# A change to a kernel

A Trainium2 kernel in raw Bass. Each change is traced through the code before it is run; then its result is given, and at the end why.

## The inputs

From the reference program:

~~~python
kernel_name = 'mk_seq_preln_d1_jaxref_r8_f338ad'
_drawn_inputs = setup_inputs
def setup_inputs(seed: int=0):
    np.random.seed(seed)
    _w = jnp.asarray
    def _L0_attn_setup():
        import jax, jax.numpy as jnp
        import numpy as np
        B, S, E, H, D = (4, 256, 128, 16, 64)
        def _large_negative_number(dtype):
            return jnp.asarray(-0.7 * jnp.finfo(dtype).max, dtype=dtype)
        key = jax.random.key(seed)
        k1, k2, k3 = jax.random.split(key, 3)
        x = jax.random.normal(k1, (B, S, E), dtype=jnp.float32)
        qkv_w = jax.random.normal(k2, (E, H, 3 * D), dtype=jnp.float32) * (1.0 / np.sqrt(E))
        qkv_b = jnp.zeros((H, 3 * D), dtype=jnp.float32)
        out_w = jax.random.normal(k3, (H, D, E), dtype=jnp.float32) * (1.0 / np.sqrt(H * D))
        out_b = jnp.zeros((E,), dtype=jnp.float32)
        return {'x': x, 'qkv_w': qkv_w, 'qkv_b': qkv_b, 'out_w': out_w, 'out_b': out_b}
    _L0_attn_in = _L0_attn_setup()
    def _L0_ffn_setup():
        import jax, jax.numpy as jnp
        import numpy as np
        TOP_K = 2
        def _ffn(x, gw, uw, dw):
            return jax.nn.silu(x @ gw.T) * (x @ uw.T) @ dw.T
        key = jax.random.key(seed)
        ks = jax.random.split(key, 8)
        w = lambda k, shape: jax.random.normal(k, shape, jnp.float32) * 0.02
        return dict(x=jax.random.normal(ks[0], (4, 256, 128), jnp.float32), gate_w=w(ks[1], (8, 128)), expert_gate=w(ks[2], (8, 352, 128)), expert_up=w(ks[3], (8, 352, 128)), expert_down=w(ks[4], (8, 128, 352)), shared_gate=w(ks[5], (352, 128)), shared_up=w(ks[6], (352, 128)), shared_down=w(ks[7], (128, 352)))
    _L0_ffn_in = _L0_ffn_setup()
    _d = {'L0_attn_x': _L0_attn_in['x'], 'L0_attn_qkv_w': _L0_attn_in['qkv_w'], 'L0_attn_qkv_b': _L0_attn_in['qkv_b'], 'L0_attn_out_w': _L0_attn_in['out_w'], 'L0_attn_out_b': _L0_attn_in['out_b'], 'L0_ffn_gate_w': _L0_ffn_in['gate_w'], 'L0_ffn_expert_gate': _L0_ffn_in['expert_gate'], 'L0_ffn_expert_up': _L0_ffn_in['expert_up'], 'L0_ffn_expert_down': _L0_ffn_in['expert_down'], 'L0_ffn_shared_gate': _L0_ffn_in['shared_gate'], 'L0_ffn_shared_up': _L0_ffn_in['shared_up'], 'L0_ffn_shared_down': _L0_ffn_in['shared_down']}
    _x0 = _d['L0_attn_x']
    _d['L0_attn_x'] = jax.random.normal(jax.random.fold_in(jax.random.key(seed), 1), (1, 2048, 128), dtype=_x0.dtype)
    del _x0
    return _d
def setup_inputs(seed=0):
    import zlib
    import numpy as np
    out = dict(_drawn_inputs(seed))
    spreads = {'L0_attn_qkv_b': (0.0, 0.1), 'L0_attn_out_b': (0.0, 0.1)}
    factors = {'L0_ffn_gate_w': 8.0,
     'L0_ffn_expert_gate': 8.0,
     'L0_ffn_expert_up': 8.0,
     'L0_ffn_expert_down': 8.0,
     'L0_ffn_shared_gate': 5.962,
     'L0_ffn_shared_up': 5.923,
     'L0_ffn_shared_down': 5.963}
    for name, (base, spread) in spreads.items():
        noise = np.random.default_rng([zlib.crc32(name.encode()), seed]).standard_normal(out[name].shape)
        drawn = base * np.exp(spread * noise) if base else spread * noise
        out[name] = jnp.asarray(drawn.astype(out[name].dtype))
    for name, factor in factors.items():
        out[name] = (out[name] * factor).astype(out[name].dtype)
    return out
~~~

## The kernel

This version passes the check below. Parts that the changes do not touch are left out, as marked.

~~~python
from contextlib import ExitStack
import concourse.bass as bass
from concourse import mybir
F32, F32R = mybir.dt.float32, mybir.dt.float32r
F16, BF16, U32 = mybir.dt.float16, mybir.dt.bfloat16, mybir.dt.uint32
ALU, ACT = mybir.AluOpType, mybir.ActivationFunctionType
AX_X = mybir.AxisListType.X
P = 128
T = 2048
BLK = 512
NB = T // BLK
NT = T // P
H, D = 16, 64
PAIRS = H // 2
VW = 2 * D + 1
GROUPS = [(b, p) for b in range(NB) for p in range(2 * (b + 1))]
NG = len(GROUPS)
PRING, STRING, BGRING = 4, 2, 2
LAG = 3
EPS = 1e-5
# ... lines 21 to 23 left out
EXPERTS = 8
# ... lines 25 to 46 left out
def background(s, first, last):
    slots = [[] for _ in range(NG)]
    if not (last and s == 1):
        for k in range(4):
            slots[k].append(("qk", k))
            slots[V_SLOTS[k]].append(("v", k))
        chunks = [("max", t, c) for t in range(NT) for c in range((t + 4) // 4)]
        share = [0.6 if ends_block(n) else 1.0 for n in range(MAX_FROM, MAX_TO)]
        room, n = 0.0, MAX_FROM - 1
        for task in chunks:
# ... lines 57 to 72 left out
PROLOGUE = sum((s for s in background(1, False, False)), [])
PROLOGUE = [t for t in PROLOGUE if not t[0].startswith("att")]
# ... lines 75 to 78 left out
BG_TOTAL = len(PROLOGUE) + N_FIRST + N_LOOP * (PAIRS - 2) + N_LAST + len(TAIL)
assert N_LOOP % BGRING == 0
def bg_base(i, first):
    return len(PROLOGUE) if first else (i - 1) * N_LOOP + (len(PROLOGUE) + N_FIRST)
def bg_bank(k_static):
    return k_static % BGRING
def wait(eng, sem, value):
    if not isinstance(value, int) or value > 0:
        eng.wait_ge(sem, value)
def layer_kernel(nc, x_t, qkv_w, qk_bias_in, v_bias, out_w, out_bias, gate_w_t, ffn_w, out_t):
    ctx = ExitStack()
    with ctx:
        def sb(name, shape, dtype):
            return ctx.enter_context(nc.sbuf_tensor(name, shape, dtype))
        def psum(name, shape, dtype):
            return ctx.enter_context(nc.psum_tensor(name, shape, dtype))
        def sem(name):
            return ctx.enter_context(nc.semaphore(name))
        res = sb("res", [P, T], F32)
        xn = sb("xn", [P, T], F32)
        xn_hi = sb("xn_hi", [P, T], F32R)
        xn_lo = sb("xn_lo", [P, T], F32R)
        q_hihi = [sb(f"q_hihi{s}", [P, T], F32R) for s in range(2)]
        k_lohi = [sb(f"k_lohi{s}", [P, T], F32R) for s in range(2)]
        q_lo_shift = [sb(f"q_lo_shift{s}", [P, T], F32R) for s in range(2)]
        k_hi_one = [sb(f"k_hi_one{s}", [P, T], F32R) for s in range(2)]
        v_parts = [sb(f"v_parts{s}", [P, NT, VW], F16) for s in range(2)]
        v32 = sb("v32", [P, 2, 4, D], F32)
        prob = sb("prob", [P, PRING, 2 * BLK], F32)
        p_hi = sb("p_hi", [P, PRING, 2 * BLK], F16)
        p_lo = sb("p_lo", [P, PRING, 2 * BLK], F16)
# ... lines 110 to 115 stand in the diff
        pv_sum = sb("pv_sum", [P, 4, D], F32)
        att32 = sb("att32", [P, BLK], F32)
        rden = sb("rden", [P, 4, 1], F32)
        att_hi = sb("att_hi", [P, BLK], F32R)
        att_lo = sb("att_lo", [P, BLK], F32R)
        w_raw = [sb(f"w_raw{s}", [P, 3 * D], F32) for s in range(2)]
        w_hi = [sb(f"w_hi{s}", [P, 2 * D], F32R) for s in range(2)]
        w_lo = [sb(f"w_lo{s}", [P, 2 * D], F32R) for s in range(2)]
        qk_bias = [sb(f"qk_bias{s}", [P, 1], F32) for s in range(2)]
        vb = [sb(f"vb{s}", [P, D], F32) for s in range(2)]
# ... lines 126 to 128 left out
        obias = sb("obias", [P, 1], F32)
        ones_mean = sb("ones_mean", [P, P], F32)
        ident = sb("ident", [P, P], F32)
        ident_bf = sb("ident_bf", [P, P], BF16)
        mask_rows = sb("mask_rows", [P, P], BF16)
        mask_cols = sb("mask_cols", [P, P], BF16)
        eps = sb("eps", [P, 1], F32)
        p_bias = sb("p_bias", [P, 1], F32)
        gate_w = sb("gate_w", [P, EXPERTS], F32)
        lg = sb("lg", [P, NT, EXPERTS], F32)
        lg_max = sb("lg_max", [P, NT, 1], F32)
        pr = sb("pr", [P, NT, EXPERTS], F32)
        pr_sum = sb("pr_sum", [P, NT, 1], F32)
        top = sb("top", [P, NT, 8], F32)
        top_at = sb("top_at", [P, NT, 8], U32)
        top_atf = sb("top_atf", [P, NT, 2], F32)
        top_w = sb("top_w", [P, NT, 2], F32)
        wsum = sb("wsum", [P, NT, 1], F32)
        iota8 = sb("iota8", [P, 1, EXPERTS], F32)
        hot = sb("hot", [P, 2, NT, EXPERTS], F32)
        comb = sb("comb", [P, NT, EXPERTS], F32)
        xw32 = sb("xw32", [P, 2, BLK], F32)
        e_raw = [sb(f"e_raw{s}", [P, 3 * FC * P], F32) for s in range(2)]
# ... lines 152 to 158 stand in the diff
        e_hi, e_lo = k_hi_one, q_lo_shift
        xw_hi, xw_lo = q_hihi, k_lohi
        w_tok = attn[:, :, :].rearrange("p a b -> p (a b)")
        comb_t = w_tok[0:EXPERTS, :]
        comb_dram = nc.dram_tensor("comb_dram", [EXPERTS, T], F32, kind="Internal").ap()
        st = psum("st", [P, STRING, 2, BLK], F32)
        bg = psum("bg", [P, BGRING, BLK], F32)
# ... lines 166 to 180 stand in the diff
        lo_dve, lo_pool = sem("lo_dve"), sem("lo_pool")
        p_used, rden_ready, pv_drained, attn_ready = sem("p_used"), sem("rden_ready"), sem("pv_drained"), sem("attn_ready")
        evac_self = sem("evac_self")
        bg_ready, bg_drained = sem("bg_ready"), sem("bg_drained")
        qk_hi_ready, k_dup_landed = sem("qk_hi_ready"), sem("k_dup_landed")
        q_dup_landed = [sem(f"q_dup_landed{b}") for b in range(NB)]
        q_lo_ready, k_lo_ready = sem("q_lo_ready"), sem("k_lo_ready")
        v_hi_ready, v_lo_ready = sem("v_hi_ready"), sem("v_lo_ready")
        neg_max_ready, shift_landed = sem("neg_max_ready"), sem("shift_landed")
        att_hi_ready, att_lo_ready = sem("att_hi_ready"), sem("att_lo_ready")
        logits_ready, router_max, router, router_exp, comb_ready = sem("logits_ready"), sem("router_max"), sem("router"), sem("router_exp"), sem("comb_ready")
        comb_t_ready, comb_t_copied, comb_stored = sem("comb_t_ready"), sem("comb_t_copied"), sem("comb_stored")
        e_landed = [sem(f"e_landed{s}") for s in range(2)]
        w_tok_landed, xw_ready, xw_hi_ready, xw_lo_ready = sem("w_tok_landed"), sem("xw_ready"), sem("xw_hi_ready"), sem("xw_lo_ready")
        e_hi_ready, e_lo_ready = sem("e_hi_ready"), sem("e_lo_ready")
# ... lines 196 to 202 stand in the diff
            if sub_on_pool(n):
                return lo_pool, G_head * pool_per_head + sum(sub_on_pool(k) for k in range(n + 1))
            return lo_dve, G_head * dve_per_head + sum(not sub_on_pool(k) for k in range(n + 1))
        def columns(n):
            b, p = GROUPS[n]
            return (256 if p == 2 * b + 1 else 0), BLK
        def blk(b):
            return slice(b * BLK, (b + 1) * BLK)
        def tile(t):
            return slice(t * P, (t + 1) * P)
# ... lines 213 to 221 left out
        def passes(eng, body):
            body(0, 1, True, False)
            with eng.Fori(0, 3) as j:
                body(j * 2 + 1, 0, False, False)
                body(j * 2 + 2, 1, False, False)
            body(7, 0, False, False)
            body(8, 1, False, True)
        block = ctx.enter_context(nc.Block())
# ... lines 230 to 236 stand in the diff
                hs = bass.ds(h, 1)
                sp.dma_start(w_raw[s][:], qkv_w[:, hs, :].rearrange("e h d -> e (h d)")).then_inc(head_w_landed[s], 16)
                sp.dma_start(qk_bias[s][:], qk_bias_in[hs, :, :].rearrange("o p c -> (o p) c")).then_inc(head_w_landed[s], 16)
                sp.dma_start(vb[s][:], v_bias[hs, :].broadcast_to([P, D])).then_inc(head_w_landed[s], 16)
            def dup_and_shift(h, s, shift_count):
                for b in range(NB):
                    sp.wait_ge(qk_hi_ready, h * NB + b + 1)
                    sp.dma_start(q_hihi[s][D:P, blk(b)].bitcast(F32), q_hihi[s][0:D, blk(b)].bitcast(F32)
                                 ).then_inc(q_dup_landed[b], 16)
                sp.dma_start(k_hi_one[s][0:D, :].bitcast(F32), k_lohi[s][D:P, :].bitcast(F32)).then_inc(k_dup_landed, 16)
                sp.wait_ge(bg_drained, shift_count)
                sp.dma_start(q_lo_shift[s][D:D + 1, :].bitcast(F32),
                             shift_row[:, :].bitcast(F32)).then_inc(shift_landed, 16)
            head_weights(0, 0)
            head_weights(1, 1)
            dup_and_shift(0, 0, len(PROLOGUE))
            def body(i, first, last):
                base = bg_base(i, first)
                for s in range(2):
                    h = i * 2 + s
                    tasks = sum(background(s, first, last), [])
                    sp.wait_ge(st_ready, h * NG + 1)
                    if s == 0:
                        wait(sp, wo_lo_ready, i)
                        sp.dma_start(wo_raw[:], out_w[bass.ds(i * P, P), :]).then_inc(wo_landed, 16)
                    if not last:
                        head_weights(h + 2, s)
                    if not (last and s == 1):
                        dup_and_shift(h + 1, 1 - s, base + tasks.index(("shift",)) + 1)
                    base = base + len(tasks)
            pairs(sp, body)
            def expert_weights(p, s, expert):
                sp.dma_start(e_raw[s][:], ffn_w[bass.ds(expert, 1), :, :].rearrange("o p w -> (o p) w")
# ... lines 270 to 272 left out
            sp.wait_ge(comb_t_copied, 4)
            sp.dma_start(comb_dram, comb_t).then_inc(comb_stored, 16)
            sp.wait_ge(comb_stored, 16)
            def body(p, s, first, last):
                if last:
                    return
                if not first:
                    sp.wait_ge(xw_ready, p * NB)
                sp.dma_start(w_tok[:], comb_dram[bass.ds(p, 1), :].broadcast_to([P, T])
# ... lines 282 to 284 left out
                sp.wait_ge(e_hi_ready, p + 1)
                sp.wait_ge(e_lo_ready, p + 1)
                expert_weights(p + 2, s, p + 1)
            passes(sp, body)
            for b in range(NB):
                done = (out_copied_act, out_copied_dve)[b % 2]
                sp.wait_ge(done, b // 2 + 1)
                sp.dma_start(out_t[:, blk(b)], xn[:, blk(b)]).then_inc(out_stored, 16)
            sp.wait_ge(out_stored, 16 * NB)
# ... lines 294 to 309 stand in the diff
                                    pattern=[[1, P]], channel_multiplier=-1).then_inc(consts, 1)
            for s in range(2):
                nc.gpsimd.memset(v_parts[s][:, :, D:D + 1], 1.0).then_inc(consts, 1)
            nc.gpsimd.memset(row_max[:], -3.0e38).then_inc(consts, 1)
            nc.gpsimd.iota(iota8[:, 0, :], pattern=[[1, EXPERTS]], base=0, channel_multiplier=0,
                           allow_small_or_imprecise_dtypes=True).then_inc(consts, 1)
            def v_low(h, s, q):
                pool.wait_ge(v_hi_ready, h * 4 + q + 1)
                nc.gpsimd.tensor_tensor(v_quad(s, q, D + 1, VW), v32[:, q % 2], v_quad(s, q, 0, D),
                                        ALU.subtract).then_inc(v_lo_ready, 1)
            def background_task(task, k, h, s, pair):
                if task[0] == "qk":
                    b = task[1]
                    pool.wait_ge(qk_hi_ready, h * NB + b + 1)
                    nc.gpsimd.tensor_tensor(q_lo_shift[s][0:D, blk(b)], qk32[0:D, b % 2], q_hihi[s][0:D, blk(b)],
                                            ALU.subtract).then_inc(q_lo_ready, 1)
                elif task[0] == "v":
                    v_low(h, s, task[1])
                elif task[0] == "att_t":
                    pool.wait_ge(att_hi_ready, pair * NB + task[1] + 1)
                    nc.gpsimd.tensor_tensor(att_lo[:], att32[:], att_hi[:], ALU.subtract).then_inc(att_lo_ready, 1)
            for task in PROLOGUE:
                background_task(task, None, 0, 0, None)
            def p_low(h, n):
# ... lines 334 to 337 left out
                a = prob[:, ring].rearrange("p (k c) -> p k c", k=2)[:, :, lo:hi]
                b = p_hi[:, ring].rearrange("p (k c) -> p k c", k=2)[:, :, lo:hi]
                o = p_lo[:, ring].rearrange("p (k c) -> p k c", k=2)[:, :, lo:hi]
                nc.gpsimd.tensor_tensor(o, a, b, ALU.subtract).then_inc(lo_pool, 1)
            def normalise(h, s, n):
# ... lines 343 to 345 left out
                nc.gpsimd.tensor_tensor(pv_sum[:], pv32[:, :, 0:D], pv32[:, :, D + 1:VW], ALU.add
                                        ).then_inc(evac_self, 1)
                pool.wait_ge(evac_self, B + 1)
                nc.gpsimd.tensor_tensor(attn[:, 4 * b:4 * b + 4, s * D:(s + 1) * D], pv_sum[:],
                                        rden[:].broadcast_to([P, 4, D]), ALU.mult).then_inc(attn_ready, 1)
            def body(i, first, last):
                for s in range(2):
                    h = i * 2 + s
                    slots = background(s, first, last)
                    for n in range(NG):
# ... lines 356 to 361 left out
                        if sub_on_pool(n):
                            p_low(h, n)
                        for task in slots[n - 1] if n else []:
                            if task[0] in ("att_t", "qk"):
                                background_task(task, None, h + 1, 1 - s, i if s else i - 1)
            pairs(pool, body)
            normalise(H - 1, 1, NG - 1)
# ... lines 369 to 381 stand in the diff
            def split_head_weights(h, s, landed):
                act.wait_ge(head_w_landed[s], landed)
                nc.scalar.copy(w_hi[s][:], w_raw[s][:, 0:2 * D]).then_inc(w_hi_ready, 1)
            def background_task(task, k, bank, h, s):
                if task[0] == "qk":
                    b = task[1]
                    act.wait_ge(bg_drained, k + 1)
                    nc.scalar.copy(q_hihi[s][0:D, blk(b)], qk32[0:D, b % 2])
                    nc.scalar.copy(k_lohi[s][D:P, blk(b)], qk32[D:P, b % 2]).then_inc(qk_hi_ready, 1)
                elif task[0] == "v":
                    q = task[1]
                    act.wait_ge(bg_drained, k + 1)
                    nc.scalar.copy(v_quad(s, q, 0, D), v32[:, q % 2]).then_inc(v_hi_ready, 1)
# ... lines 395 to 397 left out
            def exps(h, n):
                G = h * NG + n
                lo, hi = columns(n)
                act.wait_ge(st_ready, G + 1)
                wait(act, p_used, G - PRING + 1)
                src = st[:, n % STRING, :, lo:hi]
                o32 = prob[:, n % PRING].rearrange("p (k c) -> p k c", k=2)[:, :, lo:hi]
# ... lines 405 to 412 stand in the diff
                background_task(task, k, bg_bank(k), 0, 0)
            def body(i, first, last):
                base, at = bg_base(i, first), bg_base(0 if first else 1, first)
                late = None
                for s in range(2):
                    h = i * 2 + s
                    slots = background(s, first, last)
                    for n in range(NG):
                        exps(h, n)
                        for task in slots[n]:
                            if task[0] == "att_t":
                                late = (task, base, bg_bank(at), h + 1, 1 - s)
                            else:
                                background_task(task, base, bg_bank(at), h + 1, 1 - s)
                            base, at = base + 1, at + 1
# ... lines 428 to 430 left out
                        if n == 10 and not last:
                            split_head_weights(h + 2, s, (i + 2) * 48)
                        if n == 10 and s == 0:
                            act.wait_ge(wo_landed, i * 16 + 16)
                            wait(act, bg_drained, base)
# ... lines 436 to 439 left out
            layer_norm(1)
            act.wait_ge(router, 1)
            nc.scalar.activation(pr[:], lg[:], ACT.Exp).then_inc(router_exp, 1)
            for b in range(NB):
                act.wait_ge(comb_t_ready, 1)
                nc.scalar.copy(comb_t[:, blk(b)], mean_bank[b][0:EXPERTS, :]).then_inc(comb_t_copied, 1)
# ... lines 446 to 453 left out
            def body(p, s, first, last):
                for q in range(STEPS):
# ... lines 456 to 465 left out
                    if 3 <= q < 3 + NB:
                        b = q - 3
                        act.wait_ge(xw_ready, p * NB + b + 1)
                        nc.scalar.copy(xw_hi[1 - s][:, blk(b)], xw32[:, b % 2]).then_inc(xw_hi_ready, 1)
            def e_count(p, s):
                return (p + 1) * 8 + 16 if s == 0 else (p + 2) * 8
            passes(act, body)
            hidden_hi(9 * STEPS - 1, STEPS - 1)
            for b in (0, 2):
                act.wait_ge(down_done, 8 * STEPS + FC * (b + 1))
# ... lines 476 to 496 stand in the diff
                                        ).then_inc(w_lo_ready, 1)
            def background_task(task, k, bank, h, s, maxes, att):
                dve.wait_ge(bg_ready, k + 1)
                if task[0] == "qk":
                    b = task[1]
                    wait(dve, q_lo_ready, h * NB + b - 1)
                    wait(dve, k_lo_ready, h * NB + b - 1)
                    nc.vector.tensor_scalar(qk32[:, b % 2], bg[:, bank], qk_bias[s][:, 0:1], None, ALU.add
                                            ).then_inc(bg_drained, 1)
                elif task[0] == "v":
                    q = task[1]
                    wait(dve, v_lo_ready, h * 4 + q - 1)
                    nc.vector.tensor_tensor(v32[:, q % 2], bg[:, bank].rearrange("p (r c) -> p r c", r=4)[:, :, D:P],
                                            vb[s][:].unsqueeze(1).broadcast_to([P, 4, D]), ALU.add
                                            ).then_inc(bg_drained, 1)
                elif task[0] == "max":
                    t, c = task[1:]
                    nc.vector.tensor_reduce(row_max[:, t, c:c + 1], bg[:, bank, 0:max_width(t, c)], AX_X,
                                            ALU.max).then_inc(bg_drained, 1)
                    if (t, c) == (NT - 1, NB - 1):
# ... lines 517 to 519 left out
                elif task[0] == "shift":
                    wait(dve, shift_landed, h * 16)
                    nc.vector.tensor_copy(shift_row[:], bg[0:NT, bank, 0:P]).then_inc(bg_drained, 1)
                elif task[0] == "att_t":
                    wait(dve, att_lo_ready, att * NB + task[1])
                    nc.vector.tensor_copy(att32[:], bg[:, bank]).then_inc(bg_drained, 1)
                elif task[0] == "att_y":
                    b = task[1]
                    nc.vector.tensor_tensor(res[:, blk(b)], res[:, blk(b)], bg[:, bank], ALU.add
                                            ).then_inc(bg_drained, 1)
            def p_low(h, n, k):
# ... lines 531 to 535 left out
                low = nc.vector.tensor_tensor(p_lo[:, ring, cols], prob[:, ring, cols], p_hi[:, ring, cols],
                                              ALU.subtract)
                if k == 1:
                    low.then_inc(lo_dve, 1)
            def key_low(h, s, b):
                dve.wait_ge(qk_hi_ready, h * NB + b + 1)
                nc.vector.tensor_tensor(k_lohi[s][0:D, blk(b)], qk32[D:P, b % 2], k_lohi[s][D:P, blk(b)],
                                        ALU.subtract).then_inc(k_lo_ready, 1)
            def evacuate(h, n, s):
                b = GROUPS[n][0]
                B = h * NB + b
                wait(dve, attn_ready, B)
                dve.wait_ge(p_used, h * NG + n + 1)
# ... lines 549 to 558 stand in the diff
            dve.wait_ge(res_ready, 1)
            split_head_weights(0, 0)
            split_head_weights(1, 1)
            for k, task in enumerate(PROLOGUE):
                background_task(task, k, bg_bank(k), 0, 0, None, None)
                if task[0] == "qk":
                    key_low(0, 0, task[1])
            def body(i, first, last):
                base, at = bg_base(i, first), bg_base(0 if first else 1, first)
                for s in range(2):
                    h = i * 2 + s
                    slots = background(s, first, last)
                    for n in range(NG):
                        m = (n - LAG - 1) % NG
                        if ends_block(m) and not (first and s == 0 and m > n):
                            evacuate(h if m < n else h - 1, m, s if m < n else 1 - s)
                        m = (n - 1) % NG
# ... lines 576 to 578 left out
                        for item in spread(units, slots[n]):
# ... lines 580 to 582 left out
                            background_task(item, base, bg_bank(at), h + 1, 1 - s, None, i if s else i - 1)
                            base, at = base + 1, at + 1
                        for task in slots[n - 1] if n else []:
                            if task[0] == "qk":
                                key_low(h + 1, 1 - s, task[1])
                        if n == 10 and not last:
                            split_head_weights(h + 2, s)
                        if n == 10 and s == 0:
                            dve.wait_ge(wo_hi_ready, i + 1)
                            nc.vector.tensor_tensor(wo_lo[:], wo_raw[:], wo_hi[:], ALU.subtract
# ... lines 593 to 599 left out
            layer_norm(1)
# ... lines 601 to 606 left out
            logits = st[:, 0, 0, 0:NT * EXPERTS].rearrange("p (t e) -> p t e", e=EXPERTS)
            nc.vector.tensor_reduce(lg_max[:, :, 0], logits, AX_X, ALU.max).then_inc(router_max, 1)
            dve.wait_ge(router_max, 1)
            own(nc.vector.tensor_tensor(lg[:], logits, lg_max[:].broadcast_to([P, NT, EXPERTS]), ALU.subtract))
            dve.wait_ge(router_exp, 1)
            own(nc.vector.tensor_reduce(pr_sum[:, :, 0], pr[:], AX_X, ALU.add))
            own(nc.vector.reciprocal(pr_sum[:], pr_sum[:]))
            own(nc.vector.tensor_tensor(pr[:], pr[:], pr_sum[:].broadcast_to([P, NT, EXPERTS]), ALU.mult))
            for t in range(NT):
                last_max = nc.vector.max(top[:, t, :], pr[:, t, :])
            own(last_max)
            for t in range(NT):
# ... lines 619 to 621 left out
            own(nc.vector.scalar_tensor_tensor(out=wsum[:, :, 0], in0=top[:, :, 0], scalar=1e-20, in1=top[:, :, 1],
                                               op0=ALU.add, op1=ALU.add))
            own(nc.vector.reciprocal(wsum[:], wsum[:]))
            own(nc.vector.tensor_tensor(top_w[:], top[:, :, 0:2], wsum[:].broadcast_to([P, NT, 2]), ALU.mult))
            for r in range(2):
                own(nc.vector.tensor_tensor(hot[:, r], iota8[:].broadcast_to([P, NT, EXPERTS]),
                                            top_atf[:, :, r:r + 1].broadcast_to([P, NT, EXPERTS]), ALU.is_equal))
                own(nc.vector.tensor_tensor(hot[:, r], hot[:, r],
                                            top_w[:, :, r:r + 1].broadcast_to([P, NT, EXPERTS]), ALU.mult))
            nc.vector.tensor_tensor(comb[:], hot[:, 0], hot[:, 1], ALU.add).then_inc(comb_ready, 1)
            def expert_lo(p, s):
                dve.wait_ge(e_hi_ready, p + 1)
                nc.vector.tensor_tensor(e_lo[s][:, 0:3 * FC * P], e_raw[s][:], e_hi[s][:, 0:3 * FC * P],
                                        ALU.subtract).then_inc(e_lo_ready, 1)
            def hidden_lo(Q, q):
                dve.wait_ge(h_hi_ready, Q + 1)
                nc.vector.tensor_tensor(h_lo[:, q % HRING], h32[q % HRING], h_hi[:, q % HRING],
                                        ALU.subtract).then_inc(h_lo_ready, 1)
            def weighted_input(p, b):
# ... lines 641 to 643 left out
                nc.vector.tensor_tensor(xw32[:, b % 2], xn[:, blk(b)], w_tok[:, blk(b)], ALU.mult
                                        ).then_inc(xw_ready, 1)
            def weighted_lo(p, s, b):
                dve.wait_ge(xw_hi_ready, p * NB + b + 1)
                nc.vector.tensor_tensor(xw_lo[s][:, blk(b)], xw32[:, b % 2], xw_hi[s][:, blk(b)], ALU.subtract
                                        ).then_inc(xw_lo_ready, 1)
            expert_lo(0, 1)
            def body(p, s, first, last):
                for q in range(STEPS):
                    Q = p * STEPS + q
                    dve.wait_ge(silu_done, Q + 1)
                    nc.vector.tensor_tensor(h32[q % HRING], silu[q % HRING], st[:, q % 2, 1, :], ALU.mult
# ... lines 656 to 668 left out
            for b in (1, 3):
                dve.wait_ge(down_done, 8 * STEPS + FC * (b + 1))
                nc.vector.tensor_copy(xn[:, blk(b)], y_bank[b]).then_inc(out_copied_dve, 1)
        @block.tensor
        def _(pe):
            def mm3(out, w_hi_ap, w_lo_ap, x_hi_ap, x_lo_ap, start, stop, skip=False):
                nc.tensor.matmul(out, w_hi_ap, x_hi_ap, start=start, stop=False, skip_group_check=skip)
                nc.tensor.matmul(out, w_hi_ap, x_lo_ap, start=False, stop=False, skip_group_check=skip)
                return nc.tensor.matmul(out, w_lo_ap, x_hi_ap, start=False, stop=stop, skip_group_check=skip)
# ... lines 678 to 690 stand in the diff
                    b = task[1]
                    if b == 0:
                        pe.wait_ge(w_lo_ready, h + 1)
                    mm3(bg[:, bank], w_hi[s][:], w_lo[s][:], xn_hi[:, blk(b)], xn_lo[:, blk(b)], True, True
                        ).then_inc(bg_ready, 1)
                elif task[0] == "v":
                    for r in range(4):
                        mm = nc.tensor.matmul(bg[:, bank, tile(r)], xn[:, tile(4 * task[1] + r)],
                                              w_raw[s][:, D:3 * D], start=True, stop=True)
                    mm.then_inc(bg_ready, 1)
                elif task[0] == "max":
# ... lines 702 to 708 left out
                    mm = nc.tensor.matmul(bg[:, bank, 0:wide], q_hihi[s][:, tile(t)],
                                          k_lohi[s][:, c * BLK:c * BLK + wide], start=True, stop=not diagonal)
                    if diagonal:
                        mm = nc.tensor.matmul(bg[:, bank, width - P:width], ident_bf[:], mask_rows[:],
                                              start=False, stop=True)
                    mm.then_inc(bg_ready, 1)
                elif task[0] == "shift":
                    pe.wait_ge(neg_max_ready, h + 1)
                    nc.tensor.transpose(bg[0:NT, bank, 0:P], neg_max[:], ident[:]).then_inc(bg_ready, 1)
                elif task[0] == "att_t":
                    b = task[1]
                    pe.wait_ge(attn_ready, (pair * 2 + 1) * NB + b + 1)
                    for r in range(4):
                        mm = nc.tensor.transpose(bg[:, bank, tile(r)], attn[:, 4 * b + r, :], ident[:])
                    mm.then_inc(bg_ready, 1)
                elif task[0] == "att_y":
                    pe.wait_ge(wo_lo_ready, pair + 1)
                    pe.wait_ge(att_lo_ready, pair * NB + task[1] + 1)
                    mm3(bg[:, bank], wo_hi[:], wo_lo[:], att_hi[:], att_lo[:], True, True).then_inc(bg_ready, 1)
            def scores(h, s, n, k):
# ... lines 729 to 742 left out
                mm = nc.tensor.matmul(out, k_hi_one[s][0:D + 1, tile(kt)], q_lo_shift[s][0:D + 1, q],
                                      start=False, stop=not diagonal)
                if diagonal:
                    j = kt - 4 * b
                    mm = nc.tensor.matmul(st[:, n % STRING, k, tile(j)], ident_bf[:], mask_cols[:],
                                          start=False, stop=True)
                if k == 1:
                    mm.then_inc(st_ready, 1)
            def p_times_v(h, s, n, k):
# ... lines 752 to 758 left out
                kt = 2 * p + k
                for j in range(max(0, kt - 4 * b), 4):
                    out = pv4[:, j // 2, j % 2, :]
                    cols = slice(k * BLK + j * P, k * BLK + (j + 1) * P)
                    nc.tensor.matmul(out, p_hi[:, n % PRING, cols], v_parts[s][:, kt, :],
                                     start=(kt == 0 and j % 2 == 0), stop=False, skip_group_check=True)
                    mm = nc.tensor.matmul(out[:, 0:D + 1], p_lo[:, n % PRING, cols], v_parts[s][:, kt, 0:D + 1],
# ... lines 766 to 775 stand in the diff
                base, at = bg_base(i, first), bg_base(0 if first else 1, first)
                for s in range(2):
                    h = i * 2 + s
                    slots = background(s, first, last)
                    for n in range(NG):
                        m = (n - LAG) % NG
                        units = [(scores, h, s, n, 0), (scores, h, s, n, 1)]
                        if m < n:
                            units += [(p_times_v, h, s, m, 0), (p_times_v, h, s, m, 1)]
                        elif not (first and s == 0):
                            units += [(p_times_v, h - 1, 1 - s, m, 0), (p_times_v, h - 1, 1 - s, m, 1)]
                        for item in spread(units, slots[n]):
                            if callable(item[0]):
                                item[0](*item[1:])
                                continue
                            background_task(item, base, bg_bank(at), h + 1, 1 - s, i if s else i - 1)
                            base, at = base + 1, at + 1
            pairs(pe, body)
            for n in range(NG - LAG, NG):
                for k in range(2):
                    p_times_v(H - 1, 1, n, k)
            for k, task in zip((BG_TOTAL - 2, BG_TOTAL - 1), TAIL):
                background_task(task, k, bg_bank(k), None, None, PAIRS - 1)
            pe.wait_ge(bg_drained, BG_TOTAL)
            layer_norm(1)
            pe.wait_ge(xn_ready, 2 * NB)
            for t in range(NT):
                mm = nc.tensor.matmul(st[:, 0, 0, t * EXPERTS:(t + 1) * EXPERTS], xn[:, tile(t)], gate_w[:],
                                      start=True, stop=True)
            mm.then_inc(logits_ready, 1)
            pe.wait_ge(comb_ready, 1)
# ... lines 807 to 813 stand in the diff
            pe.wait_ge(comb_t_copied, NB)
            def down(Q, s, q, final):
                b, c = divmod(q, FC)
                d = slice((2 * FC + c) * P, (2 * FC + c + 1) * P)
                pe.wait_ge(h_lo_ready, Q + 1)
                mm3(y_bank[b], e_hi[s][:, d], e_lo[s][:, d], h_hi[:, q % HRING], h_lo[:, q % HRING],
                    False, final and c == FC - 1, skip=True).then_inc(down_done, 1)
            def body(p, s, first, last):
                pe.wait_ge(e_lo_ready, p + 1)
                for q in range(STEPS):
# ... lines 824 to 830 left out
                    up_hi, up_lo = (xn_hi, xn_lo) if first else (xw_hi[s], xw_lo[s])
                    mm3(st[:, q % 2, 0, :], e_hi[s][:, g], e_lo[s][:, g], xn_hi[:, blk(b)], xn_lo[:, blk(b)],
                        True, True)
                    mm3(st[:, q % 2, 1, :], e_hi[s][:, u], e_lo[s][:, u], up_hi[:, blk(b)], up_lo[:, blk(b)],
# ... lines 835 to 843 left out
def kernel(L0_attn_x, L0_attn_qkv_w, L0_attn_qkv_b, L0_attn_out_w, L0_attn_out_b, L0_ffn_gate_w,
# ... lines 845 to 861 left out
    bias = np.asarray(L0_attn_qkv_b)
    arrays = {
        "x_t": np.asarray(L0_attn_x)[0].T,
        "qkv_w": np.asarray(L0_attn_qkv_w),
        "qk_bias_in": bias[:, 0:2 * D].reshape(H, P, 1),
        "v_bias": bias[:, 2 * D:3 * D],
        "out_w": np.asarray(L0_attn_out_w).reshape(H * D, P),
        "out_bias": np.asarray(L0_attn_out_b).reshape(P, 1),
        "gate_w_t": np.asarray(L0_ffn_gate_w).T,
# ... lines 871 to 880 left out
~~~

## The check

Each version is built for the chip and then run in the instruction-level simulator with its race detector on. The run must end, and the outputs must be finite and agree with the reference within bounds. A version can fail by a data race, a semaphore race, a deadlock, NaN or inf, wrong values, a read of memory that it has not written, or a refusal by the build. The simulator fills memory that was never written with NaN and refuses most reads of bytes that still belong to an earlier tile. The race detector takes semaphore waits and drains, with what follows from them, as order. Queue order serves between TensorE's matmuls and transposes, except in the row-tile case below; on another engine it does not order a compute instruction's write after an earlier compute instruction's read, whatever the distance. It also counts as data races, when nothing orders them, two engines on one PSUM bank and 32-partition quadrant, reads included; two matmuls from different row tiles of one tiling mode into one bank and quadrant; and two Pool instructions in which different Q7 cores both read or both write the same 16 partitions, the cores being counted from each operand's start partition. A wait on an engine's compute instruction covers its earlier compute instructions. Most reads of SBUF or PSUM bytes last written under another tensor's name are refused, padding included.

## Change 1, to the kernel above

~~~diff
--- before.py
+++ after.py
@@ -110,6 +110,8 @@
         row_max = sb("row_max", [P, NT, NB], F32)
         neg_max = sb("neg_max", [P, NT], F32)
         shift_row = sb("shift_row", [NT, P], F32R)
+        std = sb("std", [P, NT], F32)
+        rstd = sb("rstd", [P, NT], F32)
         attn = sb("attn", [P, NT, 2 * D], F32)
         qk32 = sb("qk32", [P, 2, BLK], F32)
         pv32 = sb("pv32", [P, 4, VW], F32)
@@ -152,7 +154,6 @@
         h_hi = sb("h_hi", [P, HRING, BLK], F32R)
         h_lo = sb("h_lo", [P, HRING, BLK], F32R)
         sq = prob[:, 0:2, :].rearrange("p a b -> p (a b)")
-        std = prob[:, 2:4, :].rearrange("p a b -> p (a b)")
         pflat = prob[:, :, :].rearrange("p a b -> p (a b)")
         silu = [pflat[:, k * BLK:(k + 1) * BLK] for k in range(HRING)]
         h32 = [pflat[:, (HRING + k) * BLK:(HRING + k + 1) * BLK] for k in range(HRING)]
@@ -166,15 +167,17 @@
         pv = psum("pv", [P, 2, BLK], F32)
         pv4 = pv[:, :, 0:2 * VW].rearrange("p a (j c) -> p a j c", c=VW)
         mean_bank = [st[:, b // 2, b % 2, :] for b in range(NB)]
+        var_bank = bg[:, 0, :]
         y_bank = [bg[:, 0, :], bg[:, 1, :], pv[:, 0, :], pv[:, 1, :]]
-        x_landed, small_landed = sem("x_landed"), sem("small_landed")
+        x_landed = [sem(f"x_landed{b}") for b in range(NB)]
+        small_landed = sem("small_landed")
         head_w_landed = [sem(f"head_w_landed{s}") for s in range(2)]
         wo_landed, wo_hi_ready, wo_lo_ready = sem("wo_landed"), sem("wo_hi_ready"), sem("wo_lo_ready")
         w_hi_ready, w_lo_ready = sem("w_hi_ready"), sem("w_lo_ready")
         consts, pool_self = sem("consts"), sem("pool_self")
-        ones_ready = sem("ones_ready")
+        ones_ready, eps_ready = sem("ones_ready"), sem("eps_ready")
         ln_mean, ln_centered, ln_sq, ln_var = sem("ln_mean"), sem("ln_centered"), sem("ln_sq"), sem("ln_var")
-        ln_std, ln_rstd, xn_ready = sem("ln_std"), sem("ln_rstd"), sem("xn_ready")
+        ln_std, ln_rstd, ln_spread, xn_ready = sem("ln_std"), sem("ln_rstd"), sem("ln_spread"), sem("xn_ready")
         xn_hi_ready, xn_lo_ready = sem("xn_hi_ready"), sem("xn_lo_ready")
         res_ready = sem("res_ready")
         st_ready, exp_done = sem("st_ready"), sem("exp_done")
@@ -196,7 +199,7 @@
         gu_ready, silu_done, h_ready = sem("gu_ready"), sem("silu_done"), sem("h_ready")
         h_hi_ready, h_lo_ready, down_done = sem("h_hi_ready"), sem("h_lo_ready"), sem("down_done")
         out_copied_act, out_copied_dve, out_stored = sem("out_copied_act"), sem("out_copied_dve"), sem("out_stored")
-        N_CONST = 12
+        N_CONST = 10
         pool_per_head = sum(sub_on_pool(n) for n in range(NG))
         dve_per_head = NG - pool_per_head
         def lo_sem(G_head, n):
@@ -230,7 +233,7 @@
         @block.sync
         def _(sp):
             for b in range(NB):
-                sp.dma_start(res[:, blk(b)], x_t[:, blk(b)]).then_inc(x_landed, 16)
+                sp.dma_start(res[:, blk(b)], x_t[:, blk(b)]).then_inc(x_landed[b], 16)
             sp.dma_start(obias[:], out_bias).then_inc(small_landed, 16)
             sp.dma_start(gate_w[:], gate_w_t).then_inc(small_landed, 16)
             def head_weights(h, s):
@@ -294,16 +297,18 @@
         @block.gpsimd
         def _(pool):
             nc.gpsimd.memset(ones_mean[:], 1.0 / P).then_inc(ones_ready, 1)
-            nc.gpsimd.memset(eps[:], EPS).then_inc(consts, 1)
+            nc.gpsimd.memset(ident[:], 0.0).then_inc(pool_self, 1)
+            pool.wait_ge(pool_self, 1)
+            nc.gpsimd.affine_select(out=ident[:], in_=ident[:], compare_op=ALU.not_equal, fill=1.0, base=0,
+                                    pattern=[[-1, P]], channel_multiplier=1).then_inc(ones_ready, 1)
+            nc.gpsimd.memset(eps[:], EPS).then_inc(eps_ready, 1)
             nc.gpsimd.memset(p_bias[:], P_SCALE_LN).then_inc(consts, 1)
-            nc.gpsimd.memset(ident[:], 0.0).then_inc(pool_self, 1)
             nc.gpsimd.memset(ident_bf[:], 0.0).then_inc(pool_self, 1)
             nc.gpsimd.memset(mask_rows[:], 0.0).then_inc(pool_self, 1)
             nc.gpsimd.memset(mask_cols[:], 0.0).then_inc(pool_self, 1)
             pool.wait_ge(pool_self, 4)
-            for i in (ident, ident_bf):
-                nc.gpsimd.affine_select(out=i[:], in_=i[:], compare_op=ALU.not_equal, fill=1.0, base=0,
-                                        pattern=[[-1, P]], channel_multiplier=1).then_inc(consts, 1)
+            nc.gpsimd.affine_select(out=ident_bf[:], in_=ident_bf[:], compare_op=ALU.not_equal, fill=1.0, base=0,
+                                    pattern=[[-1, P]], channel_multiplier=1).then_inc(consts, 1)
             nc.gpsimd.affine_select(out=mask_rows[:], in_=mask_rows[:], compare_op=ALU.is_ge, fill=NEG, base=0,
                                     pattern=[[-1, P]], channel_multiplier=1).then_inc(consts, 1)
             nc.gpsimd.affine_select(out=mask_cols[:], in_=mask_cols[:], compare_op=ALU.is_ge, fill=NEG, base=0,
@@ -369,13 +374,17 @@
             background_task(TAIL[0], None, None, None, PAIRS - 1)
         @block.scalar
         def _(act):
+            def deviation(turn, b):
+                act.wait_ge(ln_var, turn * NB + b + 1)
+                nc.scalar.activation(std[:, 4 * b:4 * b + 4], var_bank[:, 4 * b:4 * b + 4], ACT.Sqrt, bias=eps[:]
+                                     ).then_inc(ln_std, 1)
             def layer_norm(turn):
                 for b in range(NB):
                     act.wait_ge(ln_centered, turn * NB + b + 1)
                     nc.scalar.activation(sq[:, blk(b)], xn[:, blk(b)], ACT.Square).then_inc(ln_sq, 1)
-                for b in range(NB):
-                    act.wait_ge(ln_var, turn * NB + b + 1)
-                    nc.scalar.activation(std[:, blk(b)], y_bank[b], ACT.Sqrt, bias=eps[:]).then_inc(ln_std, 1)
+                    if b:
+                        deviation(turn, b - 1)
+                deviation(turn, NB - 1)
                 for b in range(NB):
                     act.wait_ge(xn_ready, turn * NB + b + 1)
                     nc.scalar.copy(xn_hi[:, blk(b)], xn[:, blk(b)]).then_inc(xn_hi_ready, 1)
@@ -405,8 +414,9 @@
                 o16 = p_hi[:, n % PRING].rearrange("p (k c) -> p k c", k=2)[:, :, lo:hi]
                 nc.scalar.activation(o32, src, ACT.Exp, bias=p_bias[:], scale=D ** -0.5)
                 nc.scalar.activation(o16, src, ACT.Exp, bias=p_bias[:], scale=D ** -0.5).then_inc(exp_done, 1)
+            act.wait_ge(eps_ready, 1)
+            layer_norm(0)
             act.wait_ge(consts, N_CONST)
-            layer_norm(0)
             split_head_weights(0, 0, 48)
             split_head_weights(1, 1, 48)
             for k, task in enumerate(PROLOGUE):
@@ -476,21 +486,29 @@
                 nc.scalar.copy(xn[:, blk(b)], y_bank[b]).then_inc(out_copied_act, 1)
         @block.vector
         def _(dve):
+            def normal(turn, b):
+                dve.wait_ge(ln_spread, turn * NB + b + 1)
+                nc.vector.tensor_tensor(xn[:, blk(b)], xn[:, blk(b)], mean_bank[b], ALU.mult).then_inc(xn_ready, 1)
+                if b:
+                    low_part(turn, b - 1)
+            def low_part(turn, b):
+                dve.wait_ge(xn_hi_ready, turn * NB + b + 1)
+                nc.vector.tensor_tensor(xn_lo[:, blk(b)], xn[:, blk(b)], xn_hi[:, blk(b)], ALU.subtract
+                                        ).then_inc(xn_lo_ready, 1)
             def layer_norm(turn):
                 for b in range(NB):
+                    if turn == 0:
+                        dve.wait_ge(x_landed[b], 16)
                     dve.wait_ge(ln_mean, turn * NB + b + 1)
                     nc.vector.tensor_tensor(xn[:, blk(b)], res[:, blk(b)], mean_bank[b], ALU.subtract
                                             ).then_inc(ln_centered, 1)
                 for b in range(NB):
                     dve.wait_ge(ln_std, turn * NB + b + 1)
-                    nc.vector.reciprocal(std[:, blk(b)], std[:, blk(b)]).then_inc(ln_rstd, 1)
-                    dve.wait_ge(ln_rstd, turn * NB + b + 1)
-                    nc.vector.tensor_tensor(xn[:, blk(b)], xn[:, blk(b)], std[:, blk(b)], ALU.mult
-                                            ).then_inc(xn_ready, 1)
-                for b in range(NB):
-                    dve.wait_ge(xn_hi_ready, turn * NB + b + 1)
-                    nc.vector.tensor_tensor(xn_lo[:, blk(b)], xn[:, blk(b)], xn_hi[:, blk(b)], ALU.subtract
-                                            ).then_inc(xn_lo_ready, 1)
+                    nc.vector.reciprocal(rstd[:, 4 * b:4 * b + 4], std[:, 4 * b:4 * b + 4]).then_inc(ln_rstd, 1)
+                    if b:
+                        normal(turn, b - 1)
+                normal(turn, NB - 1)
+                low_part(turn, NB - 1)
             def split_head_weights(h, s):
                 dve.wait_ge(w_hi_ready, h + 1)
                 nc.vector.tensor_tensor(w_lo[s][:], w_raw[s][:, 0:2 * D], w_hi[s][:], ALU.subtract
@@ -549,10 +567,9 @@
                 nc.vector.tensor_copy(pv32[:].rearrange("p (a j) c -> p a j c", a=2), pv4).then_inc(pv_drained, 1)
                 dve.wait_ge(pv_drained, B + 1)
                 nc.vector.reciprocal(rden[:], pv32[:, :, D:D + 1]).then_inc(rden_ready, 1)
+            layer_norm(0)
             for s in range(2):
                 nc.vector.memset(k_hi_one[s][D:D + 1, :].bitcast(F32), 1.0).then_inc(consts, 1)
-            dve.wait_ge(x_landed, 16 * NB)
-            layer_norm(0)
             dve.wait_ge(small_landed, 32)
             dve.wait_ge(consts, N_CONST)
             nc.vector.tensor_scalar(res[:], res[:], obias[:, 0:1], None, ALU.add).then_inc(res_ready, 1)
@@ -678,13 +695,21 @@
             def layer_norm(turn):
                 for b in range(NB):
                     if turn == 0:
-                        pe.wait_ge(x_landed, 16 * NB)
+                        pe.wait_ge(x_landed[b], 16)
                     nc.tensor.matmul(mean_bank[b], ones_mean[:], res[:, blk(b)], start=True, stop=True
                                      ).then_inc(ln_mean, 1)
                 for b in range(NB):
                     pe.wait_ge(ln_sq, turn * NB + b + 1)
-                    nc.tensor.matmul(y_bank[b], ones_mean[:], sq[:, blk(b)], start=True, stop=True
-                                     ).then_inc(ln_var, 1)
+                    for t in range(4 * b, 4 * b + 4):
+                        mm = nc.tensor.matmul(var_bank[:, t:t + 1], sq[:, tile(t)], ones_mean[:, 0:1],
+                                              start=True, stop=True)
+                    mm.then_inc(ln_var, 1)
+                for b in range(NB):
+                    pe.wait_ge(ln_rstd, turn * NB + b + 1)
+                    for t in range(4 * b, 4 * b + 4):
+                        mm = nc.tensor.matmul(mean_bank[b][:, tile(t % 4)], rstd[:, t:t + 1].broadcast_to([P, P]),
+                                              ident[:], start=True, stop=True)
+                    mm.then_inc(ln_spread, 1)
             def background_task(task, k, bank, h, s, pair):
                 wait(pe, bg_drained, k - BGRING + 1)
                 if task[0] == "qk":
@@ -766,10 +791,9 @@
                                           start=False, stop=(kt == 4 * b + j), skip_group_check=True)
                 if k == 1:
                     mm.then_inc(p_used, 1)
-            pe.wait_ge(ones_ready, 1)
+            pe.wait_ge(ones_ready, 2)
             layer_norm(0)
             pe.wait_ge(xn_lo_ready, NB)
-            pe.wait_ge(consts, N_CONST)
             for k, task in enumerate(PROLOGUE):
                 background_task(task, k, bg_bank(k), 0, 0, None)
             def body(i, first, last):
@@ -807,7 +831,6 @@
             for t in range(NT):
                 mm = nc.tensor.transpose(mean_bank[t // 4][0:EXPERTS, tile(t % 4)], comb[:, t, :], ident[:])
             mm.then_inc(comb_t_ready, 1)
-            pe.wait_ge(ln_std, 2 * NB)
             for b in range(NB):
                 nc.tensor.matmul(y_bank[b], ident[:], res[:, blk(b)], start=True, stop=False, skip_group_check=True)
             pe.wait_ge(xn_lo_ready, 2 * NB)
~~~

### Trace

**1. The diff, hunk by hunk.**
- SBUF gains `std` and `rstd`, each [128, 16] fp32; the alias of `std` onto `prob[:, 2:4]` goes.
- `var_bank = bg[:, 0, :]`; `x_landed` becomes four semaphores; `eps_ready` and `ln_spread` are new.
- `N_CONST` goes from 12 to 10; each load of `res` increments `x_landed[b]`.
- Pool: `ident` is built first and counts on `ones_ready`; `eps` counts on `eps_ready`.
- ScalarE: `deviation` reads `var_bank[:, 4*b:4*b+4]` and writes `std`, interleaved with the squares; `layer_norm(0)` follows `eps_ready`.
- VectorE: `reciprocal` into `rstd`, `normal` multiplies `xn` by `mean_bank[b]`, `low_part` is interleaved; the `k_hi_one` memsets follow `layer_norm(0)`.
- TensorE: the variance goes into columns `t` of `var_bank`; `rstd` is spread into `mean_bank[b]`; it waits `ones_ready >= 2`; the waits on `consts` and on `ln_std >= 2 * NB` go.

**2. Counts on the constants.** Do the numbers still add up? Before, `consts` received `eps`, `p_bias`, `ident`, `ident_bf`, two masks, two `v_parts`, `row_max`, `iota8` and two VectorE memsets: 12. Removing `eps` and `ident` leaves 10, equal to `N_CONST`. `pool_self` receives 1 from the `ident` memset, waited at 1 before the others issue, then three more, waited at 4. `ones_ready` reaches 2 only after `ones_mean` and the `ident` select. `act.wait_ge(eps_ready, 1)` precedes the first `bias=eps[:]`. All four counts close.

**3. The variance matmuls.** `matmul(var_bank[:, t:t + 1], sq[:, tile(t)], ones_mean[:, 0:1])` has a 128 x 128 stationary operand and one moving column of 1/128. The result holds the variance of token `t*128 + p` on partition p, so all 128 partitions and all four quadrants are written. The columns by block:
- b = 0: columns 0 to 3, after `ln_sq >= 1`, then `ln_var` = 1.
- b = 1: columns 4 to 7, after `ln_sq >= 2`, then `ln_var` = 2.
- b = 2: columns 8 to 11, after `ln_sq >= 3`.
- b = 3: columns 12 to 15, after `ln_sq >= 4`.

`bg` is [128, 2, 512] fp32, so `bg[:, 0, :]` is 2048 bytes per partition, one bank. All sixteen columns, bytes 0 to 63, lie in it. Before the change each block had its own bank, `y_bank[b]`. `start=True` clears written-bits and not data, as the Trainium skill, "PSUM — Partial Sum Buffer", states, and nothing accumulates here, so the values survive.

**4. ScalarE's order in turn 0.** The loop unrolls to: Square 0 (`ln_sq` 1), Square 1 (`ln_sq` 2), deviation 0, Square 2 (`ln_sq` 3), deviation 1, Square 3 (`ln_sq` 4), deviation 2, deviation 3. Deviation b waits `ln_var >= b + 1` and reads columns 4b to 4b+3 of the same bank, on 128 partitions.

**5. Is deviation 0 ordered with TensorE's block 1 writes?** Forward direction: deviation 0 waits only `ln_var >= 1`, given by the last matmul of block 0. The block 1 matmuls come after that one on TensorE, so the wait does not cover them. Reverse direction: block 1 waits only `pe.wait_ge(ln_sq, 2)`, given by Square 1, which stands before deviation 0 in ScalarE's program. A wait covers earlier instructions of the engine, and deviation 0 is later. No TensorE wait on `ln_std` stands in the variance loop. So ScalarE reads columns 0 to 3 while TensorE may write columns 4 to 7, same bank, same quadrants. The same skill page states that two engines on one bank and quadrant collide even at disjoint columns, and the check counts that as a data race.

**6. The remaining trips.** Block 2 waits `ln_sq >= 3`; Square 2 follows deviation 0, so block 2 is ordered after deviation 0. Deviation 1 follows Square 2 and waits `ln_var >= 2`, so it is unordered with block 2's columns 8 to 11. Deviation 2 follows Square 3 and waits `ln_var >= 3`, so it is unordered with block 3's columns 12 to 15. Deviation 3 waits `ln_var >= 4`, after all writes, and is clean. Three unordered pairs arise per turn, and the missing edge does not depend on timing.

**7. The spread into `mean_bank[b]`.** Can it overwrite the mean before the subtraction reads it? The matmul waits `ln_rstd >= b + 1`, given by a VectorE reciprocal that follows all four subtractions, so the wait covers them. `normal` waits `ln_spread >= b + 1`, and each b has its own bank of `st`. The value is `lhsT.T @ ident`: out[m, n] = rstd[n, t], the token's factor on every feature row, which is right. `normal` overwrites `xn[:, blk(b)]`, read by Square b; the chain `ln_sq`, `ln_var`, `ln_std`, `ln_rstd`, `ln_spread` orders it. One PSUM input per VectorE instruction is legal. The stationary operand has a step of 0 along the free dimension; the Trainium skill does not say whether an fp32 matmul accepts that, so a refusal cannot be derived from the printed lines.

**8. Deadlock in the layer norm?** VectorE runs rec 0, rec 1, normal 0, rec 2, normal 1, low 0, rec 3, normal 2, low 1, normal 3, low 2, low 3. `low_part(0)` needs `xn_hi_ready >= 1`. ScalarE's first copy comes after deviation 3, which needs only `ln_centered >= 4` and `ln_var >= 4`, and then `xn_ready >= 1` from normal 0. TensorE's spread of block 2 needs rec 2, issued before low 0. Rec 3 follows low 0 and needs `ln_std >= 4`, already given. No cycle forms.

**9. `x_landed[b]`.** Each semaphore has one DMA and both readers wait 16, the full count.

**10. The dropped `pe.wait_ge(consts, N_CONST)`.** The first prologue task is `("qk", 0)`, which waits `w_lo_ready >= 1`. VectorE gives that after `dve.wait_ge(consts, N_CONST)`, so `ident_bf`, the masks and `k_hi_one` are ordered before TensorE's use. That task writes `bg[:, 0]`; `pe.wait_ge(xn_lo_ready, NB)` follows rec 3, which waited `ln_std >= 4`, so the last deviation is finished. ScalarE's wait on `consts` comes after its `layer_norm(0)`, which does not need the moved memsets.

**11. The dropped `ln_std` wait in turn 1.** `y_bank[0]` is `var_bank`. TensorE's spread of block 3 waits `ln_rstd >= 8`, which follows `ln_std >= 8`, and precedes the `y_bank` matmuls. The variance writes of turn 1 follow `pe.wait_ge(bg_drained, BG_TOTAL)`. Both are ordered. Space grows by 128 bytes per partition and five semaphores, too little to sum.

**12. Forecast.** Counts, values and the removed waits close. The fault is in steps 5 and 6: ScalarE's Sqrt reads bank `bg[:, 0]` with no order against TensorE's next variance matmuls into that bank. It lies in `layer_norm(0)`, at the start of the run, and the edge is missing on every schedule. A build refusal of the broadcast stationary operand or the one-column matmul would come earlier but is only possible. The expected first failure is a PSUM bank conflict reported as a data race.

Verdict before the run: it fails with a data race (chance of passing: 4 in 100).

### Result

The version failed with a data race.

~~~text
PsumBankConflict: PSUM bank conflict (core 0): Activation READ(bg) and the earlier PE WRITE(bg) both use PSUM bank 4, partitions 0-31, and nothing orders them: the earlier instruction is PE instruction #12 and engine Activation is only synchronized with PE instructions through #8.
Prior Instruction I-4097 :  PE Matmult out=[dt.float32@bg_set+7:[[1024, 128], [1, 1]]] in=[dt.float32@ones_mean_set:[[128, 128], [1, 1]], dt.float32@prob_set+896:[[4096, 128], [1, 128]]] start_tensor_calc=True stop_tensor_calc=True tile_size=(128, 128) tile_position=(0, 0)  update:S[ln_var]++1
Current Instruction I-825 : ACT Activation wait:S[ln_var]>=1 out=[dt.float32@std_set:[[16, 128], [1, 4]]] in=[dt.float32@bg_set:[[1024, 128], [1, 4]], dt.float32@eps_set:[[1, 128], [1, 1]], 1, 0] func=ActivationFunctionType.Sqrt  update:S[ln_std]++1
~~~

## Trying a fix

Step 5 found it: matmul #12 is block 1's last write, `bg_set+7` being column 7, while deviation 0's `ln_var >= 1` covers PE only through #8. One wait on `ln_std` before each later block supplies the missing order, including step 6's trips.

~~~diff
--- before.py
+++ after.py
@@ -701,4 +701,5 @@
                 for b in range(NB):
                     pe.wait_ge(ln_sq, turn * NB + b + 1)
+                    wait(pe, ln_std, turn * NB + b)
                     for t in range(4 * b, 4 * b + 4):
                         mm = nc.tensor.matmul(var_bank[:, t:t + 1], sq[:, tile(t)], ones_mean[:, 0:1],
~~~

Block b now starts after deviation b - 1, and deviation b still waits for block b's last matmul, so the two engines alternate on `bg[:, 0, :]` in both turns. Deviation b - 1 needs only squares up to b and the previous `ln_var`, so no cycle forms. Each later `ln_std` increment follows the wait. No space or count changes. The remaining risk is a hidden fault in the spread with its broadcast operand. Chance of passing: 88 in 100.

The patched version passed the check.

The pass confirms that one wait per later block closes the conflict, and the spread with its broadcast operand passed too; the patched version was not run on a chip. It cures the fault and keeps `var_bank`. It gives up the overlap of `deviation` b - 1 with block b's variance matmuls. Giving each block its own bank through `y_bank[b]`, at the write and the read, would be another place to mend.

## Why change 1 failed

The rule comes from the check and from the Trainium skill, "PSUM — Partial Sum Buffer": two engines must not use one bank and quadrant at once, even at disjoint columns. Before the change, one bank per block, `y_bank[b]`, protected these lines. By the same page a chip raises `PSUM_COLLISION` (status 1004) and can return wrong reads when the two accesses overlap in time; not run on a chip.

The trace in hindsight. Step 5 decided it and named the reported pair. The two further pairs of step 6 (deviation 1 with block 2, deviation 2 with block 3) were not reported; they are the same fault and go with the same added wait. The result settles the doubt of steps 7 and 12 for the check: the build accepted the broadcast stationary operand and the one-column matmul; their behaviour on a chip is not run. Step 10 took `("qk", 0)` as the first prologue task although part of `background` is left out. The patched version leaves the lines of steps 10 and 11 as they were and ran to the end, which agrees with their closures.

To carry over. When the per-block matmul outputs of a pipelined loop are packed into columns of one PSUM bank, check that each ScalarE or VectorE read of one block is ordered against TensorE's writes of every other block in that bank and quadrant. Disjoint columns in the same bank and quadrant do not separate two engines.
